# A change to a kernel

A Trainium2 kernel in raw Bass. Each change is traced through the code before it is run; then its result is given, and at the end why.

## The inputs

The reference program's inputs, by name, type and shape:

~~~text
x: float32 [128, 32, 512]
cond_128: float32 [128, 128]
fside_S_0: float32 [32]
L0_cond_W0: float32 [128, 128]
L0_cond_b0: float32 [128]
L0_cond_W1: float32 [128, 128]
L0_cond_b1: float32 [128]
L0_cond_W2: float32 [128, 8]
L0_cond_b2: float32 [8]
L0_cond_weight: float32 [8, 32, 32, 1]
L0_cond_bias_k: float32 [8, 32]
L0_ffn_A: float32 [4, 16, 512]
L0_ffn_B: float32 [4, 512, 16]
L0_ffn_Wr: float32 [4, 512]
L1_cond_weight: float32 [32, 8, 9]
L1_cond_c_weight: float32 [32, 128]
L1_ffn_w_gate: float32 [1376, 512]
L1_ffn_w_up: float32 [1376, 512]
L1_ffn_w_down: float32 [512, 1376]
~~~

## The kernel

This version passes the check below. Parts that the changes do not touch are left out, as marked.

~~~python
from contextlib import ExitStack
import numpy as np
import concourse.bass as bass
from concourse import mybir
ALU = mybir.AluOpType
ACT = mybir.ActivationFunctionType
AX = mybir.AxisListType
F32 = mybir.dt.float32
F16 = mybir.dt.float16
I32 = mybir.dt.int32
U16 = mybir.dt.uint16
RMAX = bass.bass_isa.ReduceOp.max
ds = bass.ds
P = 128
BATCH, CHAN, H = 128, 32, 512
TOK = BATCH * CHAN
TILES = TOK // P
# ... lines 18 to 20 left out
SUP = 4
KTAP, PAD = 9, 4
KUP = 64.0
KT = H // P
EXP_N, TOPK, RANK, MIX_K = 4, 2, 16, 8
ER = EXP_N * RANK
AWN = ER + EXP_N
SCALE = 16.0 / 4.0
INNER = 1376
MT = -(-INNER // P)
# ... lines 31 to 33 left out
CHUNKS = TOK // NC
HALF = TOK // 2
SPILLED = 5
DC, DT = 256, 2
DCHUNKS = TOK // DC
CH = MT * DC
BLK = 32
# ... lines 41 to 54 left out
    before = np.broadcast_to((j < e).astype(np.float32).reshape(1, -1), (P, EXP_N * EXP_N))
    after = np.broadcast_to((j > e).astype(np.float32).reshape(1, -1), (P, EXP_N * EXP_N))
# ... lines 57 to 61 left out
PE_AT = {n: i + 1 for i, n in enumerate(PE_SETUP)}
EV_AT = {n: i + 1 for i, n in enumerate(EV_SETUP)}
def pick1(ap, i):
    if isinstance(i, int):
        return ap[:, i]
    one = ap[:, ds(i, 1)]
    return one.rearrange("p a b -> p (a b)") if len(one.shape) == 3 else one.rearrange("p a b c -> p (a b) c")
class Chain:
    def __init__(self, eng, sem):
        self.eng, self.sem, self.base, self.n = eng, sem, 0, 0
# ... lines 72 to 85 left out
    def end(self, start, count, per):
        assert self.n == per, (self.n, per)
        self.base, self.n = start + count * per, 0
def build(nc, a, out):
    with ExitStack() as ctx:
        def sb(name, shape, dt):
            return ctx.enter_context(nc.sbuf_tensor("sb_" + name, shape, dt))
        def sem(name):
            return ctx.enter_context(nc.semaphore(name))
        def dram(name, shape):
            return nc.dram_tensor(name, shape, F32, kind="Internal").ap()
        KB = 1024
        WT = 8 * INNER_P * 2
        O_A, O_B, O_WG, O_WU = 0, 64 * KB, 128 * KB, 128 * KB + WT
# ... lines 100 to 117 left out
        xT = at(O_B, [8, TOK], F16)
# ... lines 119 to 123 left out
        OWN = [slice(0, P // 2), slice(P // 2, P)]
# ... lines 125 to 166 left out
        w2 = at(o + 3072, [1, MIX_K], F32)[:, 0]
        b2 = at(o + 3104, [1, MIX_K], F32)[:, 0]
        b01 = at(o + 3136, [1, 2], F32)[:, 0]
        side = at(o + 3144, [1, 1], F32)[:, 0]
        smx = at(o + 3148, [1, 4], F32)[:, 0]
        expv = at(o + 3164, [1, MIX_K], F32)[:, 0]
        att = at(o + 3196, [1, MIX_K], F32)[:, 0]
        biask = at(o + 3228, [1, CHAN], F32)[:, 0]
        attT = at(o + 3356, [1, P], F32)[:, 0]
        cw = at(o + 3868, [1, P], F32)[:, 0]
        cwT = at(o + 4380, [1, CHAN], F32)[:, 0]
        attexp = at(o + 4508, [TILES, MIX_K], F32)
        aw = at(o + 6144, [1, H], F32)[:, 0]
        bnat = at(o + 8192, [4, ER], F32)
        mixnat = at(o + 9216, [2, P], F32)
        def prep_buffers(region, o):
            return (view(region, o, [2, H], F32), view(region, o + 4 * KB, [2, H], F32),
                    view(region, o + 8 * KB, [2, 8 * P], F16), view(region, o + 12 * KB, [8, NB], F32))
        prep_a, prep_b = prep_buffers(wd_region, 0), prep_buffers(arena, O_A + 48 * KB)
        wbd = view(wd_region, 13 * KB, [2, KTAP, P // 2], F16)
        wdnat = at(O_A + 16 * KB, [KT, INNER], F32)
        xq = at(O_WU, [1, SUP * H], U16)[:, 0]
        xv = at(O_WU + 4 * KB, [2, SUP * H], F32)
        xhl = view(wd_region, 0, [2, 2, SUP * H], F16)
        gbuf = at(O_A, [2, TOK], F32)
        ubuf = at(O_A, [2, TOK], F32)
        graw = at(O_A + 32 * KB, [2, HALF], F32)
        gq = at(O_A + 48 * KB, [1, HALF], U16)[:, 0]
        sq = at(O_A + 52 * KB, [1, HALF], U16)[:, 0]
        sig = at(O_A + 56 * KB, [1, HALF], F32)[:, 0]
        nv = at(O_WG, [2, HALF], F32)
        R_OFF = O_B
        R_END = R_OFF + (MT - SPILLED) * TOK * 4
# ... lines 200 to 205 stand in the diff
        qu = at(O_A + 40 * KB, [2, HALF], U16)
        vg = at(O_A + 48 * KB, [1, HALF], F32)[:, 0]
        vu = (at(O_A + 56 * KB, [1, HALF], F32)[:, 0], at(R_END, [1, HALF], F32)[:, 0])
        assert R_END + HALF * 4 <= O_WU + WT
        o = O_A
        pd = at(o, [2, SPILLED * DC], F32)
        o += 2 * SPILLED * DC * 4
        qd = at(o, [1, CH], U16)[:, 0]
        o += CH * 2
        vd = at(o, [1, CH], F32)[:, 0]
        o += CH * 4
        hd = at(o, [2, 2 * CH], F16)
        o += 2 * CH * 4
        ob = at(o, [2, DT * H], F32)
        o += 2 * DT * H * 4
        otmp = at(o, [2, H], F32)
        o += 2 * H * 4
        assert o <= R_OFF
        x1b = at(R_END, [2, DT * H], F32)
        assert R_END + 2 * DT * H * 4 <= O_WU + WT
        cst = sb("cst", [P, C_END], F32)
        id16 = sb("id16", [P, P], F16)
        ones = sb("ones", [P, P], F32)
        ctxcol = sb("ctxcol", [P, TILES], F32)
        gS = sb("gS", [P, MT], F32)
        uS = sb("uS", [P, MT], F32)
        dS = sb("dS", [P, KT], F32)
        dR = sb("dR", [P, KT], F32)
        rS = sb("rS", [P, 2, 1], F32)
        rowv = sb("rowv", [P, H], F32)
        dgS = sb("dgS", [P, P], F32)
        st_hi = sb("st_hi", [P, 2 * MT], F32)
        st_lo = sb("st_lo", [P, 2 * MT], F32)
        st = sb("st", [P, 5, 2], F32)
        red = sb("red", [P, 5, 2], F32)
        rg = sb("rg", [P, 5, 16], F32)
        vm = sb("vm", [P, 4], F32)
        vmq = sb("vmq", [P, 2], U16)
        st2 = sb("st2", [P, 2], F32)
        ident = cst[:, C_ID:C_ID + P]
        bank = [ctx.enter_context(nc.psum_tensor(f"bank{i}", [P, 512], F32)) for i in range(8)]
        X, G, S, U, O = range(5)
        SC, INV, ZP, NSC, NINV, NZP = 0, 1, 2, 3, 4, 12
        def par(which, col):
# ... lines 250 to 257 stand in the diff
        s_wdn = sem("down_rows_loaded")
        s_pe = sem("setup_pe")
        s_ev = sem("setup_evacuated")
        s_act = sem("setup_act")
        s_wbd = sem("conv_weights_split")
        s_hi0 = sem("x1_high")
        s_lo0 = sem("x1_low")
        s_zero = sem("zeroed")
        s_none = sem("carries_waits")
        dch = sem("vector_steps")
        pch = sem("pool_steps")
        s_xin = sem("xin_loaded")
        s_xres = sem("xres_loaded")
        s_bd = sem("mix_ready")
        s_y0 = sem("y0_done")
        s_y0e = sem("y0_evacuated")
        s_ze = sem("z_evacuated")
        s_d4 = sem("logits_shifted")
        s_exp = sem("gates_exp")
        s_gm = sem("gated_mid")
        s_gt = sem("gated_mid_turned")
        s_gte = sem("gated_mid_copied")
        s_dl = sem("delta_done")
        s_x1 = sem("x1_ready")
        s_x1o = sem("x1_stored")
        s_cv = sem("conv_done")
        s_cve = sem("conv_evacuated")
        wn_in = [sem(f"wn_loaded{i}") for i in range(2)]
        wn_used = [sem(f"wn_used{i}") for i in range(2)]
        hl_ready = [sem(f"w_split{i}") for i in range(2)]
        hl_turned = [sem(f"w_turned{i}") for i in range(2)]
        wt_copied = [sem(f"w_copied{i}") for i in range(2)]
        s_mixn = sem("setup_loaded_pool")
        s_z1 = sem("z_tile_done")
        s_dg = sem("diagonal_ready")
        s_row = sem("row_scales_done")
        s_ob = sem("out_ready")
        s_st = sem("stats_ready")
        s_red = sem("range_reduced")
        s_par = sem("range_known")
        s_vm = sem("largest_gate")
        s_vma = sem("largest_gate_act")
        xq_q = sem("x_quantised")
        xq_v = sem("x_integer")
        xq_hi = sem("x_high")
        xq_lo = sem("x_low")
        xq_t = sem("x_turned")
        xq_ed = sem("x_turned_copied_dve")
        xq_ea = sem("x_turned_copied_act")
        g_mm = sem("gate_mm")
        g_ev = sem("gate_evacuated")
        g_st = [sem(f"gate_stored{i}") for i in range(2)]
        g_rd = sem("gate_reduced")
        u_mm = sem("up_mm")
        u_ev = sem("up_evacuated")
        u_st = [sem(f"up_stored{i}") for i in range(2)]
        u_rd = sem("up_reduced")
        s_gin = [sem(f"gate_loaded{i}") for i in range(2)]
        s_gq = sem("gate_quantised")
        s_nv = sem("gate_integer")
        s_sig = sem("sigmoid_done")
        s_sq = sem("sigmoid_quantised")
# ... lines 320 to 325 stand in the diff
        s_vg2 = sem("product_gate_integer")
        s_vu2 = sem("product_up_integer")
        s_po = sem("product_ready")
        s_pos = [sem(f"product_stored{i}") for i in range(2)]
        s_din = [sem(f"down_input_loaded{i}") for i in range(2)]
        s_dq = sem("down_quantised")
        s_dv = sem("down_integer")
        s_dhi = sem("down_high")
        s_dlo = sem("down_low")
        s_dmm = sem("down_mm")
        s_dev = sem("down_evacuated")
# ... lines 337 to 342 stand in the diff
        GATED_AFTER = 3
        TURN_AFTER = {t: 2 * (GROUPS - 1) + k for k, t in enumerate((0, 1, 2, 3, 5))}
        assert max(TURN_AFTER.values()) == MT - 1
        UNIT_AFTER = {5: 0, 7: 1}
        LAST_UNIT_AFTER = {2: 0, 4: 1}
        def settle_wait(eng, *waits):
            for s, v in waits:
                eng.wait_ge(s, v)
            eng.sem_inc(s_none, 1)
        MIX_STEPS = 14
        def mix(eng, E, pc, g):
            def part(k, dst, lo=0, n=P):
                rep = attrep[lo:lo + n, g * GT:(g + 1) * GT, k] if isinstance(g, int) else \
                    attrep[lo:lo + n, ds(g * GT, GT), k]
                s_ = [n, GT, CHAN]
                return E.tensor_tensor(dst, mixT[lo:lo + n, k].unsqueeze(1).broadcast_to(s_),
                                       rep.unsqueeze(2).broadcast_to(s_), ALU.mult)
            acc = mixacc[:, 0].rearrange("p (t o) -> p t o", t=GT)
            tmp = [mixtmp[:, j].rearrange("p (t o) -> p t o", t=GT) for j in range(2)]
            pc(part(0, acc))
            for k in range(1, MIX_K):
                pc.then(part(k, tmp[k % 2]))
                if k < MIX_K - 1:
                    pc(E.tensor_tensor(acc, acc, tmp[k % 2], ALU.add))
            pc.settle()
            if not isinstance(g, int):
                eng.wait_ge(s_y0, g * GT)
            for b in range(BPT):
                r = slice(CHAN * b, CHAN * (b + 1))
                E.tensor_tensor(mixbd[r, :, r], acc[r], tmp[(MIX_K - 1) % 2][r], ALU.add).then_inc(s_bd, 1)
            eng.wait_ge(s_bd, g * BPT + BPT)
        block = ctx.enter_context(nc.Block())
        @block.sync
        def _(sp):
# ... lines 377 to 401 left out
            with sp.Fori(0, GROUPS - 1) as g:
# ... lines 403 to 409 left out
                for s in range(2):
                    settle_wait(sp, (wn_used[s], g + 2))
# ... lines 412 to 422 left out
            for s in range(2):
                sp.sem_inc(g_st[s], 16)
            def load_units(m):
                settle_wait(sp, (wn_used[0], m + U0 + 1))
                sp.dma_start(wn[:, 0], wu_v[ds(m * P, P), :]).then_inc(wn_in[0], 16)
                settle_wait(sp, (wn_used[1], m + U1 + 1))
                sp.dma_start(wn3[:, 1], wd_v[:, :, ds(m * P, P)]).then_inc(wn_in[1], 16)
            def load_last_units():
                sp.wait_ge(wn_used[0], MT - 1 + U0 + 1)
                sp.dma_start(wn[0:LAST, 0], wu_v[(MT - 1) * P:INNER, :]).then_inc(wn_in[0], 16)
                sp.wait_ge(wn_used[1], MT - 1 + U1 + 1)
                sp.dma_start(wn3[:, 1, :, 0:LAST], wd_v[:, :, (MT - 1) * P:INNER]).then_inc(wn_in[1], 16)
            gd_v, ud_v, sd_v, od_v = (t.rearrange("m p t -> p m t") for t in (gd, ud, sd, od))
            def store_gate(m, slot):
                sp.wait_ge(g_ev, (m + 1) * CHUNKS + 4)
                sp.dma_start(pick1(gd_v, m), gbuf[:, slot]).then_inc(g_st[slot], 16)
            load_units(0)
            store_gate(0, 0)
            with sp.Fori(0, (MT - 3) // 2) as i:
                for s in range(2):
                    load_units(i * 2 + s + 1)
                    store_gate(i * 2 + s + 1, 1 - s)
            load_units(MT - 2)
            store_gate(MT - 2, 1)
            load_last_units()
            store_gate(MT - 1, 0)
            def load_gate(m, half):
                sp.wait_ge(s_gq, m * 2 + half - 1)
                sp.dma_start(graw[:, half], pick1(gd_v, m)[:, half * HALF:(half + 1) * HALF])\
                    .then_inc(s_gin[half], 16)
            def store_gated(m, half):
                settle_wait(sp, (s_pr, m * 2 + half + 1))
                sp.dma_start(pick1(sd_v, m)[:, half * HALF:(half + 1) * HALF], nv[:, half]).then_inc(s_pst[half], 16)
# ... lines 456 to 466 stand in the diff
                sp.wait_ge(g_st[s], 16 + 16 * N_SLOT[s])
                sp.sem_inc(u_st[1 - s], 16)
                sp.sem_inc(s_pst[s], 16)
            for half in range(2):
                sp.dma_start(graw[:, half], gd_v[:, 0, half * HALF:(half + 1) * HALF]).then_inc(s_gin[half], 16)
            load_gate(1, 0)
            store_gated(0, 0)
            store_up(0, 0)
# ... lines 475 to 511 stand in the diff
            def load_chunk(c, slot):
                src = od_v[:, :, c * DC:(c + 1) * DC] if isinstance(c, int) else od_v[:, :, ds(c * DC, DC)]
                sp.dma_start(pd[:, slot].rearrange("p (m t) -> p m t", m=SPILLED), src).then_inc(s_din[slot], 16)
            def load_x1(c, slot):
                sp.dma_start(x1b[:, slot].rearrange("p (i h) -> p i h", i=DT), rows_of(rows, c))\
                    .then_inc(s_x1i[slot], 16)
            def store_out(c, slot):
                settle_wait(sp, (s_ob, c * DT + DT))
                sp.dma_start(rows_of(out_v, c), ob[:, slot].rearrange("p (i h) -> p i h", i=DT))\
                    .then_inc(s_out[slot], 16)
            sp.wait_ge(s_pos[0], 16 + 16 * SPILLED)
            sp.wait_ge(s_pos[1], 16 + 16 * SPILLED)
            sp.wait_ge(s_q2u, 2 * MT)
            for c in range(2):
                load_chunk(c, c)
            sp.wait_ge(s_par, 5)
            for c in range(2):
                sp.sem_inc(s_out[c], 16)
                load_x1(c, c)
            with sp.Fori(0, (DCHUNKS - 2) // 2) as i:
                for s in range(2):
                    settle_wait(sp, (s_dq, i * 4 + s * 2 + 1))
                    load_chunk(i * 2 + s + 2, s)
                    store_out(i * 2 + s, s)
                    load_x1(i * 2 + s + 2, s)
            for c in (DCHUNKS - 2, DCHUNKS - 1):
                store_out(c, c % 2)
            for s in range(2):
                sp.wait_ge(s_out[s], 16 + 16 * (DCHUNKS // 2))
        @block.vector
        def _(dve):
            ch = Chain(dve, dch)
            V = nc.vector
# ... lines 545 to 560 left out
            dve.sem_inc(u_rd, 2)
# ... lines 562 to 609 left out
            def prep(buffers, u, slot, norm, clear=False, factor=None):
# ... lines 611 to 621 left out
                last = V.tensor_tensor(wi.rearrange("p (b k) -> p b k", k=BLK),
                                       w.rearrange("p (b k) -> p b k", k=BLK), b(wsc[:, 2]), ALU.mult)
                if clear:
                    ch.then(last)
                    pad = wn[LAST:P, 0] if slot == 0 else wn[:, 1].rearrange("p (t i) -> p t i", t=KT)[:, :, LAST:P]
                    last = V.memset(pad, 0.0)
                last.then_inc(wn_used[slot], 1)
                dve.wait_ge(wn_used[slot], u + 2)
                ch(V.tensor_scalar(wi, wi, MAGIC, MAGIC, ALU.add, ALU.subtract))
                if norm is not None:
                    ch.then(V.tensor_reduce(wsc[:, 4, 0:1], wsc[:, 1], AX.X, ALU.max))
                    power_of_two(wsc[:, 4, 1:2], wsc[:, 4, 0:1])
                    if factor is None:
# ... lines 635 to 661 left out
            def z_out(g):
                for h in range(2):
                    rows = aggb[:, 0, h * SUP + g * GT:h * SUP + g * GT + SUP] if isinstance(g, int) else \
# ... lines 665 to 703 left out
            def add_delta(g):
# ... lines 705 to 708 left out
                for s in range(2):
                    settle_wait(dve, (s_hi0, g * 4 + s * 2 + 2))
# ... lines 711 to 715 left out
            def y_range(g, part):
                lo, hi = PARTS[part]
                dve.wait_ge(s_cve, g * GT + hi + 2)
                v = y1[:, g * GT + lo:g * GT + hi] if isinstance(g, int) else y1[:, ds(g * GT + lo, hi - lo)]
                col = g * len(PARTS) + part
                col = slice(col, col + 1) if isinstance(g, int) else ds(col, 1)
# ... lines 722 to 729 left out
            with dve.Fori(0, GROUPS - 1) as g:
# ... lines 731 to 738 left out
            ch.end(start, GROUPS - 1, PER)
# ... lines 740 to 746 left out
            def known_range(which, n, k=None):
# ... lines 748 to 756 left out
                ch.then(V.tensor_scalar(r, red[:, which, :], 0.0, 1.0 if k is None else k, ALU.max, ALU.mult))
# ... lines 758 to 766 left out
                if k is not None:
# ... lines 768 to 774 left out
            def x_integer(c, s):
                dve.wait_ge(xq_q, c + 1)
                dve.wait_ge(xq_hi, c + 1)
                if not (isinstance(c, int) and c < 2):
# ... lines 779 to 784 left out
            def x_copy(c):
                for t in range(3):
                    dve.wait_ge(xq_t, c * SUP + t + 1 + 2 * SUP)
                    tile = c * SUP + t
                    dst = xT[:, :, tile * P:(tile + 1) * P] if isinstance(c, int) else xT[:, :, ds(tile * P, P)]
# ... lines 790 to 796 left out
            with dve.Fori(0, (CHUNKS - 2) // 2) as i:
# ... lines 798 to 805 left out
            def raw_range(m, half, buf, slot, ev, rd):
                dve.wait_ge(ev, m * CHUNKS + (half + 1) * CHUNKS // 2 + 4)
                col = m * 2 + half
                col = slice(col, col + 1) if isinstance(m, int) else ds(col, 1)
                v = buf[:, slot, half * HALF:(half + 1) * HALF]
                ch(V.tensor_reduce(st_hi[:, col], v, AX.X, ALU.max))
                last = V.tensor_reduce(st_lo[:, col], v, AX.X, ALU.min)
                if half == 0:
                    ch(last)
                else:
                    last.then_inc(rd, 1)
            def gate_range(m, slot):
                for half in range(2):
                    raw_range(m, half, gbuf, slot, g_ev, g_rd)
            def units(m, clear=False):
                prep(prep_b, m + U0, 0, uS[:, m:m + 1] if isinstance(m, int) else uS[:, ds(m, 1)], clear,
                     factor=par(X, SC))
                prep(prep_b, m + U1, 1, None, clear)
            gate_range(0, 0)
            start = ch.start()
            PER = 2 * (PREP_G + PREP_D + 3)
            with dve.Fori(0, (MT - 3) // 2) as i:
                ch.iteration(start, i, PER)
                for s in range(2):
                    units(i * 2 + s)
                    gate_range(i * 2 + s + 1, 1 - s)
            ch.end(start, (MT - 3) // 2, PER)
            units(MT - 3)
            gate_range(MT - 2, 1)
            units(MT - 2, clear=True)
            units(MT - 1)
            gate_range(MT - 1, 0)
            dve.wait_ge(g_rd, 2 + MT)
            known_range(G, 2 * MT)
            dve.sem_inc(s_par, 1)
            dve.wait_ge(s_vma, 1)
            V.tensor_scalar(vm[:, 0:1], vmq[:, 0:1], -1.0, par(G, ZP), ALU.mult, ALU.add).then_inc(s_vm, 1)
            dve.wait_ge(s_vma, 2)
# ... lines 844 to 874 stand in the diff
            def product(k, half, dst):
                n = k * 2 + half
                dve.wait_ge(s_q2g, n + 1)
                dve.wait_ge(s_po, n + 2)
                V.tensor_scalar(vg, qg[:, half], par(S, ZP), None, ALU.subtract).then_inc(s_vg2, 1)
                settle_wait(dve, (s_vg2, n + 1), (s_vu2, n + 1))
                V.tensor_tensor_reduce(dst, vg, vu[half], 1.0, st2[:, 1:2], ALU.mult, ALU.max,
                                       st2[:, 1:2]).then_inc(s_po, 1)
                dve.wait_ge(s_po, n + 3)
                col = slice(n, n + 1) if isinstance(n, int) else ds(n, 1)
                ch.then(V.tensor_reduce(st_lo[:, col], dst, AX.X, ALU.min))
            def keep(m, half):
                return pick1(kept, m - SPILLED)[:, half * HALF:(half + 1) * HALF]
            for k in range(2):
                for half in range(2):
                    product(k, half, keep(MT - 1 - k, half))
            start = ch.start()
            with dve.Fori(0, SPILLED) as m:
                ch.iteration(start, m, 2)
                for half in range(2):
                    settle_wait(dve, (s_pos[half], m * 16 + 16))
                    product(m + 2, half, prod[:, half])
            ch.end(start, SPILLED, 2)
            for half in range(2):
                dve.wait_ge(s_pos[half], 16 + 16 * SPILLED)
            for m in range(SPILLED, MT - 2):
                for half in range(2):
                    product(m + 2, half, keep(m, half))
            ch.then(V.tensor_tensor(vm[:, 3:4], par(S, SC), par(U, SC), ALU.mult))
            ch(V.tensor_reduce(st[:, O, 1:2], st_lo[:, 0:2 * MT], AX.X, ALU.min, negate=True))
            ch(V.tensor_scalar(st[:, O, 0:1], st2[:, 1:2], 1.0, None, ALU.mult))
            known_range(O, 0, k=vm[:, 3:4])
            dve.sem_inc(s_par, 1)
            def d_integer(c, s):
                settle_wait(dve, (s_dq, c * 2 + 2))
# ... lines 910 to 921 left out
            def d_room(pair, s):
                dve.wait_ge(s_x1i[s], pair * 16 + 16)
                dve.wait_ge(s_out[s], pair * 16 + 16)
# ... lines 925 to 931 left out
            with dve.Fori(0, (DCHUNKS - 2) // 2) as i:
# ... lines 933 to 942 left out
        def _(act):
# ... lines 944 to 955 left out
            act.sem_inc(u_ev, 4)
# ... lines 957 to 967 left out
            def copy_weights(u, slot, dst):
                settle_wait(act, (hl_turned[slot], u + 2))
                A.activation(dst, bank[4 + slot][:, :].bitcast(F16).rearrange("p (a b) -> p a b", a=8), ACT.Copy)\
                    .then_inc(wt_copied[slot], 1)
            def y0_out(g, between=None):
                for t in range(GT):
# ... lines 974 to 977 left out
                    if between is not None and t in (1, 3):
# ... lines 979 to 991 left out
            def conv_out(g, t):
                settle_wait(act, (s_cv, g * GT + t + 1))
                tile = g * GT + t
                bias = ctxcol[:, tile:tile + 1] if isinstance(g, int) else ctxcol[:, ds(tile, 1)]
                A.activation(pick1(y1, tile), bank[t % 2][:, :], ACT.Identity, bias=bias, scale=1.0 / KUP)\
# ... lines 997 to 1001 left out
            with act.Fori(0, GROUPS - 1) as g:
# ... lines 1003 to 1016 left out
            for t in range(GT):
                conv_out(GROUPS - 1, t)
                m = TURN_AFTER.get(t)
                if m is not None:
                    copy_weights(m // 2, m % 2, wgT[:, :, m * P:(m + 1) * P])
            def x_quant(c):
                settle_wait(act, (xq_v, c + 1))
                v = y1[:, c * SUP:(c + 1) * SUP] if isinstance(c, int) else y1[:, ds(c * SUP, SUP)]
# ... lines 1025 to 1030 left out
            def x_copy(c):
                settle_wait(act, (xq_t, c * SUP + SUP + 2 * SUP))
                tile = c * SUP + SUP - 1
                dst = xT[:, :, tile * P:(tile + 1) * P] if isinstance(c, int) else xT[:, :, ds(tile * P, P)]
                A.activation(dst, bank[7][:, :].bitcast(F16).rearrange("p (a b) -> p a b", a=8), ACT.Copy)\
                    .then_inc(xq_ea, 1)
            def first_gate_out(c, s):
                settle_wait(act, (g_mm, c + 1))
                dst = gbuf[:, 0, c * NC:(c + 1) * NC] if isinstance(c, int) else gbuf[:, 0, ds(c * NC, NC)]
# ... lines 1040 to 1050 left out
            with act.Fori(0, (CHUNKS - 4) // 2) as i:
# ... lines 1052 to 1060 left out
            x_copy(CHUNKS - 1)
            for c in range(CHUNKS - 3, CHUNKS):
                first_gate_out(c, c % 2)
            def raw_out(pair, m, slot, c, buf, place, mm, ev, rd, stored, scale):
                if c == 0:
                    act.wait_ge(stored[slot], pair * 16 + 16)
                    act.wait_ge(rd, m + 1)
                settle_wait(act, (mm, m * CHUNKS + c + 1))
                col = scale[:, m:m + 1] if isinstance(m, int) else scale[:, ds(m, 1)]
                A.activation(buf[:, place, c * NC:(c + 1) * NC], bank[c % 4][:, :], ACT.Copy, scale=col)\
                    .then_inc(ev, 1)
            def copy_unit(m, slot):
                if slot == 0:
                    copy_weights(m + U0, 0, wuT[:, :, m * P:(m + 1) * P] if isinstance(m, int) else
                                 wuT[:, :, ds(m * P, P)])
                else:
                    copy_weights(m + U1, 1, wdT8[:, m] if isinstance(m, int) else
                                 wdT8[:, ds(m, 1)].rearrange("p a b c -> p (a b) c"))
            def gate_step(pair, slot):
                m = pair * 2 + slot
                for c in range(CHUNKS):
                    raw_out(pair, m, slot, c, gbuf, slot, g_mm, g_ev, g_rd, g_st, gS)
                    if c in UNIT_AFTER:
                        copy_unit(m - 1, UNIT_AFTER[c])
            with act.Fori(0, (MT - 1) // 2) as i:
                gate_step(i, 1)
                gate_step(i + 1, 0)
            def gate_quant(m, half):
                n = m * 2 + half
                act.wait_ge(s_gin[half], m * 16 + 16)
                act.wait_ge(s_nv, n + 1)
                A.activation(gq, graw[:, half], ACT.Identity, bias=par(G, ZP), scale=par(G, INV)).then_inc(s_gq, 1)
            def gate_sigmoid(m, half):
                n = m * 2 + half
# ... lines 1095 to 1105 stand in the diff
                            act.wait_ge(s_par, 2)
                            A.activation(vmq[:, 0:1], par(G, 5), ACT.Identity, bias=par(G, ZP), scale=par(G, INV))\
                                .then_inc(s_vma, 1)
                            act.wait_ge(s_vm, 1)
                            A.activation(vm[:, 1:2], vm[:, 0:1], ACT.Sigmoid, scale=par(G, NSC)).then_inc(s_vma, 1)
                            for s in range(2):
                                act.wait_ge(g_st[s], 16 + 16 * N_SLOT[s])
                    elif c == 1:
                        gate_quant(m - 1, 1)
                    elif c == 3:
                        gate_sigmoid(m - 1, 1)
                    if c == 5:
                        gate_quant(m, 0)
                    if c == 7:
# ... lines 1120 to 1130 stand in the diff
                A.activation(qg[:, half], gate, ACT.Identity, bias=par(S, ZP), scale=par(S, NINV)).then_inc(s_q2g, 1)
                A.activation(qu[:, half], up, ACT.Identity, bias=par(U, ZP), scale=par(U, INV)).then_inc(s_q2u, 1)
                settle_wait(act, (s_q2u, n + 1))
                A.activation(vu[half], qu[:, half], ACT.Identity, bias=par(U, NZP)).then_inc(s_vu2, 1)
            act.wait_ge(s_par, 4)
            for half in range(2):
                factors(0, half, nv[:, half], ubuf[:, 1, half * HALF:(half + 1) * HALF])
# ... lines 1138 to 1147 stand in the diff
                    c = i * 2 + s
                    act.wait_ge(s_din[s], i * 16 + 16)
                    act.wait_ge(s_dv, c + 1)
                    A.activation(qd[:, 0:SPILLED * DC], pd[:, s], ACT.Identity, bias=par(O, ZP), scale=par(O, INV))\
                        .then_inc(s_dq, 1)
                    A.activation(qd[:, SPILLED * DC:].rearrange("p (m t) -> p m t", t=DC), kept[:, :, ds(c * DC, DC)],
                                 ACT.Identity, bias=par(O, ZP), scale=par(O, INV)).then_inc(s_dq, 1)
                    act.wait_ge(s_dv, c + 2)
                    act.wait_ge(s_dmm, c * DT + DT)
                    A.activation(hd[:, s, 0:CH], vd, ACT.Copy).then_inc(s_dhi, 1)
        @block.gpsimd
        def _(pool):
            G_ = nc.gpsimd
            pc = Chain(pool, pch)
            def load(dst, src, signal):
                pool.dma_start(dst, src).then_inc(signal, 16)
            load(cw[0:CHAN, :], a["L1_cond_c_weight"], s_mixn)
            mix_v = a["L0_cond_weight"].rearrange("k o i a -> (k o) (i a)").rearrange("(t p) i -> p t i", p=P)
            for j in range(BPT):
                load(mixnat[:, :, CHAN * j:CHAN * (j + 1)], mix_v, s_mixn)
                load(side[CHAN * j:CHAN * (j + 1), :], a["fside_S_0"].rearrange("(p a) -> p a", a=1), s_mixn)
            pool.wait_ge(s_bd, BPT)
            start = pc.start()
            with pool.Fori(0, GROUPS - 1) as i:
                pc.iteration(start, i, MIX_STEPS)
                mix(pool, G_, pc, i + 1)
            pc.end(start, GROUPS - 1, MIX_STEPS)
            for which in (X, G, S, U, O):
                pool.wait_ge(s_st, which + 1)
                G_.partition_all_reduce(red[:, which, :], st[:, which, :], P, RMAX).then_inc(s_red, 1)
        @block.tensor
        def _(pe):
            T = nc.tensor
            for s in range(2):
# ... lines 1182 to 1190 left out
            for t in range(KT):
                last = T.transpose(bank[1][:, t * AWN:(t + 1) * AWN], aw[0:AWN, t * P:(t + 1) * P],
                                   cst[0:AWN, C_ID:C_ID + AWN])
            last.then_inc(s_pe, 1)
            for t in range(4):
                last = T.transpose(bank[2][0:ER, t * P:(t + 1) * P], bnat[:, t], ident)
            last.then_inc(s_pe, 1)
            for t in range(2):
                last = T.transpose(bank[3][:, t * P:(t + 1) * P], mixnat[:, t], ident)
            last.then_inc(s_pe, 1)
# ... lines 1201 to 1212 left out
            for b in range(BPT):
                last = T.matmul(bank[1][CHAN * b:CHAN * (b + 1), 0:TILES], biask[0:MIX_K, :], attT_v[:, b],
                                start=True, stop=True)
            last.then_inc(s_pe, 1)
            condT_v = condT.rearrange("d (t b) -> d b t", b=BPT)
            for b in range(BPT):
                last = T.matmul(bank[2][CHAN * b:CHAN * (b + 1), 0:TILES], cwT, condT_v[:, b], start=True, stop=True)
            last.then_inc(s_pe, 1)
# ... lines 1221 to 1223 left out
            for t in range(KT):
                last = T.matmul(bank[4][:, 0:AWN], ones[:, :], awT[:, t], start=(t == 0), stop=(t == KT - 1))
            last.then_inc(s_pe, 1)
            def turn(wsp, u, slot):
                pe.wait_ge(hl_ready[slot], u + 1)
                pe.wait_ge(wt_copied[slot], u + 1)
                for b in range(8):
                    last = T.transpose(b16(4 + slot)[:, b * P:(b + 1) * P], wsp[:, slot, b * P:(b + 1) * P], id16[:, :])
                last.then_inc(hl_turned[slot], 1)
            pe.wait_ge(s_ev, EV_AT["sumaw"])
            def y0(g, t):
                pe.wait_ge(s_y0e, g * GT + t + 1)
                for k in range(KT):
                    last = T.matmul(bank[t % 2][:, k * P:(k + 1) * P], xin[:, t, k * P:(k + 1) * P], mixbd[:, t],
                                    start=True, stop=True)
                last.then_inc(s_y0, 1)
            def z(g, t):
                pe.wait_ge(s_y0e, g * GT + t + 3)
                for k in range(KT):
                    last = T.matmul(bank[2 + t // SUP][:, (t % SUP) * AWN:(t % SUP + 1) * AWN],
                                    y0T[:, t % 2, k * P:(k + 1) * P], awT[:, k], start=(k == 0), stop=(k == KT - 1))
                last.then_inc(s_z1, 1)
            def mixed(g):
                pe.wait_ge(s_bd, g * BPT + BPT)
                pe.wait_ge(s_xin, g * 16 + 16)
                if not isinstance(g, int):
# ... lines 1250 to 1256 left out
            def turn_gated(g):
                if isinstance(g, int):
                    pe.wait_ge(s_gm, g + 1)
                else:
                    settle_wait(pe, (s_gm, g + 1), (wt_copied[0], g), (wt_copied[1], g))
                for h in range(2):
                    for t in range(SUP):
                        last = T.transpose(bank[4 + h][0:ER, t * P:(t + 1) * P], gmid[:, h * SUP + t], ident)
                    last.then_inc(s_gt, 1)
# ... lines 1266 to 1272 left out
            def convolve(g, t):
# ... lines 1274 to 1276 left out
                for k in range(KTAP):
# ... lines 1278 to 1280 left out
                    for i in range(2):
                        last = T.matmul(bank[t % 2][OWN[i], :], wbd[OWN[i], 1, k], xpair[i][OWN[i], t, k:k + H],
                                        start=False, stop=(k == KTAP - 1))
                last.then_inc(s_cv, 1)
# ... lines 1285 to 1287 left out
            with pe.Fori(0, GROUPS - 1) as g:
# ... lines 1289 to 1299 left out
            for t in range(GT):
                convolve(GROUPS - 1, t)
                m = TURN_AFTER.get(t)
                if m is not None:
                    turn(prep_a[2], m // 2, m % 2)
            def x_turn(c, s):
                pe.wait_ge(xq_lo, c + 1)
                for t in range(SUP):
# ... lines 1308 to 1311 left out
                    for b in range(8):
                        src = xhl[:, s, b // KT, t * H + (b % KT) * P:t * H + (b % KT + 1) * P]
                        last = T.transpose(b16(4 + t)[:, b * P:(b + 1) * P], src, id16[:, :])
                    last.then_inc(xq_t, 1)
            pe.wait_ge(wt_copied[0], U0 + 1)
            pe.wait_ge(wt_copied[1], U1 + 1)
            def product(w, m, rhs_of, dst):
                n = 0
                for k in range(KT):
                    for wh, xh in ((0, 0), (0, 1), (1, 0)):
                        blk = wh * KT + k
                        lhs = w[:, blk, m * P:(m + 1) * P] if isinstance(m, int) else w[:, blk, ds(m * P, P)]
                        last = T.matmul(dst, lhs, rhs_of(xh * KT + k), start=(n == 0), stop=(n == 3 * KT - 1))
                        n += 1
                return last
            def first_gate(c, s):
                settle_wait(pe, (xq_ed, c * 3 + 6), (xq_ea, c + 2), (g_ev, c + 3))
                product(wgT, 0, lambda b: xT[:, b, c * NC:(c + 1) * NC] if isinstance(c, int) else
# ... lines 1330 to 1332 left out
            with pe.Fori(0, (CHUNKS - 2) // 2) as i:
# ... lines 1334 to 1339 left out
            def project(m, w, mm, ev, unit=None, after=UNIT_AFTER):
                for c in range(CHUNKS):
                    pe.wait_ge(ev, m * CHUNKS + c + 1)
                    product(w, m, lambda b: xT[:, b, c * NC:(c + 1) * NC], bank[c % 4][:, :]).then_inc(mm, 1)
                    if unit is not None and c in after:
# ... lines 1345 to 1347 left out
            with pe.Fori(0, MT - 1) as i:
                project(i + 1, wgT, g_mm, g_ev, i)
            pe.wait_ge(g_ev, MT * CHUNKS + 4)
            project(0, wuT, u_mm, u_ev, MT - 1, LAST_UNIT_AFTER)
            pe.wait_ge(wt_copied[0], U0 + MT + 1)
            with pe.Fori(0, MT - 1) as i:
                project(i + 1, wuT, u_mm, u_ev)
# ... lines 1355 to 1359 left out
            def down(c, s):
                pe.wait_ge(s_dlo, c + 1)
                for t in range(DT):
                    pe.wait_ge(s_dev, c * DT + t + 1)
                    n = 0
                    for m in range(MT):
                        for vh, wh in ((0, 0), (0, 1), (1, 0)):
                            o_ = vh * CH + m * DC + t * P
                            last = T.matmul(bank[s * DT + t][:, :], hd[:, s, o_:o_ + P], wdT[:, m, wh],
                                            start=(n == 0), stop=(n == 3 * MT - 1))
                            n += 1
                    last.then_inc(s_dmm, 1)
            pe.wait_ge(u_ev, MT * CHUNKS + 4)
            with pe.Fori(0, DCHUNKS // 2) as i:
# ... lines 1374 to 1391 left out
~~~

## The check

Each version is built for the chip and then run in the instruction-level simulator with its race detector on. The run must end, and the outputs must be finite and agree with the reference within bounds. A version can fail by a data race, a semaphore race, a deadlock, NaN or inf, wrong values, a read of memory that it has not written, or a refusal by the build. The simulator fills memory that was never written with NaN and refuses most reads of bytes that still belong to an earlier tile.

## Change 1, to the kernel above

~~~diff
--- before.py
+++ after.py
@@ -200,6 +200,7 @@
         kept = at(R_OFF, [MT - SPILLED, TOK], F32)
         pin = at(O_A, [2, HALF], F32)
         uin = at(O_A + 16 * KB, [2, HALF], F32)
+        pin0, uin0 = (kept[:, i].rearrange("p (a b) -> p a b", a=2) for i in (1, 2))
         pin9 = kept[:, 3].rearrange("p (a b) -> p a b", a=2)
         prod = kept[:, 0].rearrange("p (a b) -> p a b", a=2)
         qg = at(O_A + 32 * KB, [2, HALF], U16)
@@ -250,8 +251,8 @@
             return rg[:, which, col:col + 1]
         x1d = dram("x1_rows", (TOK, H))
         gd = dram("gate_raw", (MT, P, TOK))
-        ud = dram("up_raw", (MT, P, TOK))
-        sd = dram("gated_raw", (MT, P, TOK))
+        ud = dram("up_raw", (MT - 2, P, TOK))
+        sd = dram("gated_raw", (MT - 1, P, TOK))
         od = dram("product_raw", (SPILLED, P, TOK))
         s_load = sem("setup_loaded")
         s_wk = sem("conv_weights_loaded")
@@ -320,6 +321,7 @@
         s_pr = sem("gated_ready")
         s_pst = [sem(f"gated_stored{i}") for i in range(2)]
         s_p9 = sem("late_gate_product_loaded")
+        s_pin0 = [sem(f"first_product_inputs_loaded{i}") for i in range(2)]
         s_pin = [sem(f"product_inputs_loaded{i}") for i in range(2)]
         s_q2g = sem("product_gate_quantised")
         s_q2u = sem("product_up_quantised")
@@ -337,6 +339,7 @@
         s_x1i = [sem(f"x1_loaded{i}") for i in range(2)]
         s_out = [sem(f"out_stored{i}") for i in range(2)]
         N_SMALL = 15
+        N_UP = (MT // 2, (MT - 2) // 2)
         N_SLOT = ((MT + 1) // 2, MT // 2)
         U0, U1 = N_SLOT
         PAIR_AFTER = {5: 0, 6: 1}
@@ -456,11 +459,10 @@
             def store_up(m, slot):
                 sp.wait_ge(u_ev, (m + 1) * CHUNKS + 4)
                 sp.dma_start(pick1(ud_v, m), ubuf[:, 1 - slot]).then_inc(u_st[slot], 16)
-            def up_step(m, slot, last=False):
+            def up_step(m, slot):
                 load_gate(m, 1)
                 store_gated(m - 1, 1)
-                if not last:
-                    load_gate(m + 1, 0)
+                load_gate(m + 1, 0)
                 store_gated(m, 0)
                 store_up(m, slot)
             for s in (1, 0):
@@ -475,37 +477,43 @@
             with sp.Fori(0, (MT - 3) // 2) as i:
                 for s in range(2):
                     up_step(i * 2 + s + 1, 1 - s)
-            up_step(MT - 2, 1)
-            up_step(MT - 1, 0, last=True)
-            store_gated(MT - 1, 1)
+            load_gate(MT - 2, 1)
+            store_gated(MT - 3, 1)
+            load_gate(MT - 1, 0)
+            store_gated(MT - 2, 0)
+            load_gate(MT - 1, 1)
+            store_gated(MT - 2, 1)
             for s in range(2):
-                sp.wait_ge(u_st[s], 16 + 16 * N_SLOT[s])
-                sp.wait_ge(s_pst[s], 16 + 16 * MT)
+                sp.wait_ge(u_st[s], 16 + 16 * N_UP[s])
+                sp.wait_ge(s_pst[s], 16 + 16 * (MT - 1))
                 sp.sem_inc(s_pos[s], 16)
             sp.wait_ge(u_ev, MT * CHUNKS + 4)
             for half in range(2):
                 sp.dma_start(pin9[:, half], sd_v[:, MT - 2, half * HALF:(half + 1) * HALF]).then_inc(s_p9, 16)
-            def load_factors(k, half):
-                m = k - 2
-                sp.wait_ge(s_q2u, k * 2 + half - 1)
-                sp.dma_start(pin[:, half], pick1(sd_v, m)[:, half * HALF:(half + 1) * HALF])\
-                    .then_inc(s_pin[half], 16)
-                sp.dma_start(uin[:, half], pick1(ud_v, m)[:, half * HALF:(half + 1) * HALF])\
-                    .then_inc(s_pin[half], 16)
+            def load_factors(m, half, gate, up, loaded):
+                sp.dma_start(gate[:, half], pick1(sd_v, m)[:, half * HALF:(half + 1) * HALF])\
+                    .then_inc(loaded[half], 16)
+                sp.dma_start(up[:, half], pick1(ud_v, m)[:, half * HALF:(half + 1) * HALF])\
+                    .then_inc(loaded[half], 16)
             def store_product(m, half):
                 settle_wait(sp, (s_po, (m + 2) * 2 + half + 3))
                 sp.dma_start(pick1(od_v, m)[:, half * HALF:(half + 1) * HALF], prod[:, half])\
                     .then_inc(s_pos[half], 16)
             for half in range(2):
-                load_factors(2, half)
+                load_factors(0, half, pin0, uin0, s_pin0)
+            for half in range(2):
+                sp.wait_ge(s_q2u, 3 + half)
+                load_factors(1, half, pin, uin, s_pin)
             with sp.Fori(0, SPILLED) as m:
                 for half in range(2):
-                    load_factors(m + 3, half)
+                    store_product(m, half)
                 for half in range(2):
-                    store_product(m, half)
-            with sp.Fori(0, MT - 3 - SPILLED) as i:
+                    settle_wait(sp, (s_q2u, m * 2 + half + 7))
+                    load_factors(m + 2, half, pin, uin, s_pin)
+            with sp.Fori(SPILLED, MT - 4) as m:
                 for half in range(2):
-                    load_factors(i + SPILLED + 3, half)
+                    settle_wait(sp, (s_q2u, m * 2 + half + 7))
+                    load_factors(m + 2, half, pin, uin, s_pin)
             out_v = out.rearrange("(t b) o h -> (b o) t h", b=BPT)
             def rows_of(v, c):
                 return v[:, c * DT:(c + 1) * DT] if isinstance(c, int) else v[:, ds(c * DT, DT)]
@@ -844,31 +852,38 @@
             ch.then(V.tensor_scalar(vmq[:, 1:2], vm[:, 1:2], SIG_ONE, None, ALU.mult))
             ch.then(V.tensor_tensor(vm[:, 2:3], vm[:, 0:1], vmq[:, 1:2], ALU.mult))
             ch.then(V.tensor_scalar(st[:, S, 0:1], vm[:, 2:3], -1.0, None, ALU.mult))
-            def gated(m, half, m_up, half_up, place):
+            def gated(m, half, beside=None):
                 n = m * 2 + half
                 dve.wait_ge(s_gq, n + 1)
                 dve.wait_ge(s_pst[half], m * 16 + 16)
                 V.tensor_scalar(nv[:, half], gq, -1.0, par(G, ZP), ALU.mult, ALU.add).then_inc(s_nv, 1)
-                raw_range(m_up, half_up, ubuf, place, u_ev, u_rd)
+                if beside is not None:
+                    m_up, half_up, place = beside
+                    raw_range(m_up, half_up, ubuf, place, u_ev, u_rd)
                 dve.wait_ge(s_sig, n + 1)
                 V.tensor_scalar(sq, sig, SIG_ONE, None, ALU.mult).then_inc(s_sq, 1)
                 settle_wait(dve, (s_sq, n + 2))
                 V.tensor_tensor_reduce(nv[:, half], nv[:, half], sq, 1.0, st2[:, 0:1], ALU.mult, ALU.max,
                                        st2[:, 0:1]).then_inc(s_pr, 1)
-            gated(0, 0, 0, 0, 1)
+            gated(0, 0, (0, 0, 1))
             start = ch.start()
-            with dve.Fori(0, (MT - 1) // 2) as i:
+            with dve.Fori(0, (MT - 3) // 2) as i:
                 ch.iteration(start, i, 6)
                 for s in range(2):
                     m = i * 2 + s + 1
-                    gated(m - 1, 1, m - 1, 1, 1 - s)
-                    gated(m, 0, m, 0, s)
-            ch.end(start, (MT - 1) // 2, 6)
-            gated(MT - 1, 1, MT - 1, 1, 1)
+                    gated(m - 1, 1, (m - 1, 1, 1 - s))
+                    gated(m, 0, (m, 0, s))
+            ch.end(start, (MT - 3) // 2, 6)
+            gated(MT - 3, 1, (MT - 3, 1, 1))
+            gated(MT - 2, 0, (MT - 2, 0, 0))
+            gated(MT - 2, 1, (MT - 2, 1, 0))
+            gated(MT - 1, 0, (MT - 1, 0, 1))
+            gated(MT - 1, 1)
             dve.wait_ge(s_pr, 2 * MT)
             ch(V.tensor_scalar(st[:, S, 1:2], st2[:, 0:1], 1.0, None, ALU.mult))
             ch.then(V.tensor_scalar(vm[:, 3:4], par(G, SC), 1.0 / SIG_ONE, None, ALU.mult))
             known_range(S, 0, k=vm[:, 3:4])
+            raw_range(MT - 1, 1, ubuf, 1, u_ev, u_rd)
             dve.wait_ge(u_rd, 2 + MT)
             known_range(U, 2 * MT)
             dve.sem_inc(s_par, 2)
@@ -1095,11 +1110,19 @@
                 act.wait_ge(s_nv, n + 2)
                 act.wait_ge(s_sq, n + 1)
                 A.activation(sig, nv[:, half], ACT.Sigmoid, scale=par(G, NSC)).then_inc(s_sig, 1)
-            def up_step(pair, slot):
+            def up_step(pair, slot, last=False):
                 m = pair * 2 + slot
                 for c in range(CHUNKS):
                     raw_out(pair, m, slot, c, ubuf, 1 - slot, u_mm, u_ev, u_rd, u_st, uS)
-                    if isinstance(m, int):
+                    if last:
+                        for h, (quantise, sigmoid) in enumerate(((0, 1), (2, 4), (5, 6))):
+                            at_ = (m - 1, 1) if h == 0 else (m, h - 1)
+                            if c == quantise:
+                                gate_quant(*at_)
+                            if c == sigmoid:
+                                gate_sigmoid(*at_)
+                        continue
+                    if isinstance(m, int) and m == 0:
                         if c in LAST_UNIT_AFTER:
                             copy_unit(MT - 1, LAST_UNIT_AFTER[c])
                         if c == 5:
@@ -1120,11 +1143,11 @@
                         gate_sigmoid(m, 0)
             act.wait_ge(g_rd, 2 + MT - 1)
             up_step(0, 0)
-            with act.Fori(0, (MT - 1) // 2) as i:
+            with act.Fori(0, (MT - 3) // 2) as i:
                 up_step(i, 1)
                 up_step(i + 1, 0)
-            gate_quant(MT - 1, 1)
-            gate_sigmoid(MT - 1, 1)
+            up_step((MT - 2) // 2, 1)
+            up_step((MT - 1) // 2, 0, last=True)
             def factors(k, half, gate, up):
                 n = k * 2 + half
                 settle_wait(act, (s_po, n + 1))
@@ -1138,10 +1161,13 @@
             act.wait_ge(s_p9, 32)
             for half in range(2):
                 factors(1, half, pin9[:, half], ubuf[:, 0, half * HALF:(half + 1) * HALF])
-            with act.Fori(0, MT - 2) as i:
+            for half in range(2):
+                act.wait_ge(s_pin0[half], 32)
+                factors(2, half, pin0[:, half], uin0[:, half])
+            with act.Fori(0, MT - 3) as i:
                 for half in range(2):
                     act.wait_ge(s_pin[half], i * 32 + 32)
-                    factors(i + 2, half, pin[:, half], uin[:, half])
+                    factors(i + 3, half, pin[:, half], uin[:, half])
             act.wait_ge(s_par, 5)
             with act.Fori(0, DCHUNKS // 2) as i:
                 for s in range(2):
~~~

### Trace

1. The hunks in order.
 - `pin0, uin0` are new views on `kept[1]` and `kept[2]`.
 - `ud` shrinks to MT-2 tiles and `sd` to MT-1.
 - `s_pin0` is a new semaphore pair. `N_UP` is a new count.
 - SP `up_step` loses `last`. The SP tail drops the stores of up tiles 9, 10 and gated tile 10.
 - `load_factors` is re-signed. SP's product loops now store before loading, and the second runs `Fori(SPILLED, MT - 4)`.
 - DVE `gated` takes an optional `beside`. Its loop is one trip shorter with the tail unrolled, and the last `raw_range` moves after `known_range(S, ...)`.
 - ACT `up_step` gains `last`, which moves the gate work for m=10 to other chunks.
 - ACT `factors(2)` reads `pin0/uin0`, and its loop runs MT-3 trips.

2. Constants. MT = 11, HALF = 2048, SPILLED = 5, and N_SLOT = (6, 5). CHUNKS = 8, as the chunk cases 0..7 imply. N_UP = (5, 4). Up tiles 0..8 are stored: slot 0 takes 0,2,4,6,8 (five) and slot 1 takes 1,3,5,7 (four), which agrees.

3. Are `ud` and `sd` still indexed in bounds? `store_up` covers m=0, then i*2+s+1 for i=0..3, so 1..8. That is nine tiles, 0..8. `store_gated` reaches tile 9, so ten tiles. The loads read `sd` 0..8 plus tile MT-2 = 9 through `pin9`, and `ud` 0..8. All are in bounds and every tile read was stored. Gated tile 10 stays in `nv`, and up tiles 10 and 9 stay in `ubuf[:, 1]` and `ubuf[:, 0]`, where `factors(0)` and `factors(1)` read them. `place = 1 - slot` gives 1 for m=10 and 0 for m=9, which matches.

4. Does ACT's `raw_out` still meet its `stored` waits once stores are removed? For m=9, `u_st[1] >= 4*16+16` = 80: `sem_inc` 16 plus four stores = 80. For m=10, `u_st[0] >= 96`: 16 plus five = 96. The SP tail waits `16 + 16 * N_UP[s]` = 96 and 80, and `s_pst >= 176` against 16 plus ten stores. All are reachable exactly.

5. SP tail order: load_gate(9,1) waits `s_gq` 18, store_gated(8,1) waits `s_pr` 18, load_gate(10,0) waits `s_gq` 19, store_gated(9,0) waits `s_pr` 19, load_gate(10,1) waits `s_gq` 20, store_gated(9,1) waits `s_pr` 20. Each `graw[half]` load needs the quantise of the same half one tile earlier, which is count 2m+half-1. This closes.

6. Could the moved gate work on ACT deadlock with DVE and SP?
 - For m=9 (int, not 0) the `elif` arms run: quant(8,1) at c=1, sigmoid(8,1) at c=3, quant(9,0) at c=5, sigmoid(9,0) at c=7.
 - For m=10, c=0: `raw_out` needs `u_rd >= 11`, which is 2 plus tiles 0..8. `raw_range(8,1)` sits in `gated(8,1)`, fed at m=9. Then quant(9,1) waits `s_gin[1] >= 160` and `s_nv >= 20`, which `gated(9,0)` supplies.
 - c=1: sigmoid(9,1), n=19, waits `s_nv` 21 and `s_sq` 20. Both come from DVE work already fed.
 - c=2: quant(10,0) waits `s_nv` 21 and `s_gin[0]` 176. load_gate(10,0) needs only `s_gq` 19 after store_gated(8,1).
 - c=4: sigmoid(10,0) waits `s_nv` 22, for which DVE needs `s_gq` 21 and `s_pst[0] >= 176`, meaning store (9,0). It also waits `s_sq` 21, from gated(9,1), whose `raw_range(9,1)` wants `u_ev` 84, reached at the end of m=9.

7. Continuing. `gated(10,0)` runs `raw_range(10,0)`, wanting `u_ev >= 88`: 4 plus 80 plus four chunks of m=10, so c=3 done. ACT reaches c=4 without waiting for that range. c=5: quant(10,1) waits `s_nv` 22, supplied, and load_gate(10,1). c=6: sigmoid(10,1) waits `s_nv` 23, where DVE first finishes gated(10,0) (sigmoid given at c=4), then needs `s_pst[1] >= 176`, the store of (9,1) that SP issues after `s_pr` 20. `s_sq >= 22` comes from gated(10,0). This is why the last `raw_range(10,1)`, which needs `u_ev` 92, must not sit inside `gated(10,1)` before work ACT needs; its placement after is harmless. There is no cycle: chunk 7 follows c=6 without depending on DVE.

8. Are the single buffers `gq`, `sq`, `sig` safe at the tighter spacing? A `gq` rewrite waits `s_nv` n+1, a `sig` rewrite waits `s_sq` n+1, and the `sq` rewrite waits `s_sig` n+1, behind a sigmoid that waited `s_nv` n+2, which DVE raises after the previous `sq` reader. The Trainium skill states that DVE is strict FIFO but warns that a read-after-write on it needs a semaphore. The `sq` read has one (`settle_wait(dve, (s_sq, n + 2))`). `st2` is carried from the previous reduce, which precedes the `sq` op whose completion is awaited. The `nv` read-after-write passes through ACT (`s_nv` to `s_sig`). Dropping `beside` removes no wait these rest on.

9. Chain counts: per pass two half-1 ranges (one `ch` each) and two half-0 ranges (two each) make 6, matching `ch.end(start, (MT - 3) // 2, 6)`. Loop trips: i=0..3, m=1..8; the tail does (8,1) place 1, (9,0) place 0, (9,1) place 0, (10,0) place 1, and the later (10,1) place 1. Gated calls total 22, so `s_pr >= 22` is met. `u_rd >= 13` = 2+11 is met after the moved range, before `known_range(U, ...)` needs column 21. The body of `known_range` is partly left out; the printed call order S then U matches the pool loop.

10. Whose bytes do `pin0` and `uin0` cover? `kept` starts at 64 KB with 16 KB per tile, so `kept[1]` is 80-96 KB and `kept[2]` 96-112 KB, both inside `xT` (64-128 KB). Can PE still read `xT`? SP has passed `wait_ge(u_ev, MT * CHUNKS + 4)` = 92, so ACT evacuated every up chunk and all those matmuls are finished. The source stores are complete by the full `u_st` and `s_pst` waits. ACT waits `s_pin0[half] >= 32`, both 16s. Next writers: `product(8)` and `product(9)` into `kept[1]`, `kept[2]`. Each first waits `s_q2g` 17 or more, after `factors(2)` on the FIFO ACT. This closes.

11. Is `pin/uin` reload order right? `pin` half 0 covers `ubuf[:, 0]` half 0, read by factors(1,0), n=2, so `s_q2u` 3. `uin` half 0 covers `ubuf[:, 1]` half 0, read earlier. The wait `3 + half` fits; old stores from `ubuf` are awaited. In the loop at m=0, tile 2 replaces tile 1, read by factors(3), n=6+half, count 7+half = `m*2+half+7`. At m=4, tile 6 waits 15+half; at m=6, tile 8 waits 19+half, factors(9). Tiles are 1, then 2..6, then 7, 8: eight pairs for ACT's `MT - 3` = 8 trips. Both increments of one pair are consumed before the next pair is issued, so the skill's warning about two DMAs on one semaphore is respected.

12. Can store-before-load hang? At m=0 SP waits `s_po` 7 and 8, product(2), fed by `pin0`; its `s_pos` wait of 16 is already met. At m=1 it waits product(3), fed by tile 1 loaded before the loop. At m=2 it waits product(4), fed by tile 2 loaded at m=0. So loads run one tile ahead. At m=4, product(6) uses tile 4 loaded at m=2. The final `s_pos` 96 and `s_q2u` 22 are reached.

13. Operands: `pin0` rearranges `[P, 4096]` into `[P, 2, 2048]`, a contiguous SBUF view legal for DMA and ACT. `factors(2)` gets plain ints. Two extra semaphores are small against the 256 on the core, of which some are reserved.

14. No fault was found. The riskiest new access is the load into `pin0/uin0` over `xT`; it closes on `sp.wait_ge(u_ev, MT * CHUNKS + 4)`. The second risk, the c=0..6 interleave in the last ACT step, resolves with exact counts. The forecast is a pass, with slight doubt for the omitted lines.

Verdict before the run: it passes the check (chance of passing: 90 in 100).

### Result

The version passed the check.

## Why change 1 passed

A near version failed with a semaphore race:

~~~text
SemaphoreRace: Activation (I-3370) waits for semaphore $176 product_inputs_loaded0 >= 32, which can be met by SP (I-368) (incremented it to 16), SP (I-369) (incremented it to 32) and also by SP (I-373) (incremented it to 48), SP (I-374) (incremented it to 64): on hardware the wait may pass after either.
~~~

From that version to this one (the hunks that bear on the fault; one other is left out):

~~~diff
--- before.py
+++ after.py
@@ -322,4 +322,5 @@
         s_pst = [sem(f"gated_stored{i}") for i in range(2)]
         s_p9 = sem("late_gate_product_loaded")
+        s_pin0 = [sem(f"first_product_inputs_loaded{i}") for i in range(2)]
         s_pin = [sem(f"product_inputs_loaded{i}") for i in range(2)]
         s_q2g = sem("product_gate_quantised")
@@ -490,7 +491,9 @@
             for half in range(2):
                 sp.dma_start(pin9[:, half], sd_v[:, MT - 2, half * HALF:(half + 1) * HALF]).then_inc(s_p9, 16)
-            def load_factors(m, half, gate, up):
-                sp.dma_start(gate[:, half], pick1(sd_v, m)[:, half * HALF:(half + 1) * HALF]).then_inc(s_pin[half], 16)
-                sp.dma_start(up[:, half], pick1(ud_v, m)[:, half * HALF:(half + 1) * HALF]).then_inc(s_pin[half], 16)
+            def load_factors(m, half, gate, up, loaded):
+                sp.dma_start(gate[:, half], pick1(sd_v, m)[:, half * HALF:(half + 1) * HALF])\
+                    .then_inc(loaded[half], 16)
+                sp.dma_start(up[:, half], pick1(ud_v, m)[:, half * HALF:(half + 1) * HALF])\
+                    .then_inc(loaded[half], 16)
             def store_product(m, half):
                 settle_wait(sp, (s_po, (m + 2) * 2 + half + 3))
@@ -498,8 +501,8 @@
                     .then_inc(s_pos[half], 16)
             for half in range(2):
-                load_factors(0, half, pin0, uin0)
+                load_factors(0, half, pin0, uin0, s_pin0)
             for half in range(2):
                 sp.wait_ge(s_q2u, 3 + half)
-                load_factors(1, half, pin, uin)
+                load_factors(1, half, pin, uin, s_pin)
             with sp.Fori(0, SPILLED) as m:
                 for half in range(2):
@@ -1160,9 +1163,9 @@
                 factors(1, half, pin9[:, half], ubuf[:, 0, half * HALF:(half + 1) * HALF])
             for half in range(2):
-                act.wait_ge(s_pin[half], 32)
+                act.wait_ge(s_pin0[half], 32)
                 factors(2, half, pin0[:, half], uin0[:, half])
             with act.Fori(0, MT - 3) as i:
                 for half in range(2):
-                    act.wait_ge(s_pin[half], i * 32 + 64)
+                    act.wait_ge(s_pin[half], i * 32 + 32)
                     factors(i + 3, half, pin[:, half], uin[:, half])
             act.wait_ge(s_par, 5)
~~~

The place most likely to break was the hand-over from the first input pair to the second. `load_factors(1, half, pin, uin, s_pin)` waits only for `s_q2u >= 3 + half`, which `factors(1, half)` raises. ACT's wait for tile 0 comes later, in front of `factors(2, half, ...)`, so both pairs can be in flight at once.

In the near version both pairs incremented `s_pin`. The message names the result: the wait `product_inputs_loaded0 >= 32` can be met by I-368 and I-369 (to 16 and 32) or by I-373 and I-374 (to 48 and 64). The differing lines give tile 0 its own `s_pin0` and lower the loop's wait from `i * 32 + 64` to `i * 32 + 32`.

Later pairs may share `s_pin`. The load at m=0 waits for `s_q2u >= 7 + half`, raised by `factors(3, half)`, and ACT issues that only after its wait of 32 on `s_pin[half]`. The same link holds for each later m.

The deciding rule is in the message and in the Trainium skill's DMA page: two DMAs in flight on one semaphore can fill each other's count, since each engine's increment arrives separately. Here the two agree. The near version's behaviour on a chip was not run.

The trace in hindsight. The forecast was right. Step 11 decided it: "Both increments of one pair are consumed before the next pair is issued", with step 10 noting the separate wait `s_pin0[half] >= 32`; that tiles 0 and 1 can be in flight together was not spelled out.

Step 7 is false in one reason: the last `raw_range(10,1)` "must not sit inside `gated(10,1)` before work ACT needs". Inside `gated`, the range stands after the increment to `s_nv` 23, and `s_sq` 22 comes from `gated(10,0)`; ACT could reach chunk 7 anyway, so no cycle follows.

Step 9 leaned on the left-out body of `known_range`, and steps 6, 7 and 12 on initial counts set in left-out lines; the pass settles these for the simulator.

To carry over. When an extra set of buffers lets one more pair of loads be issued ahead, check whether the new load is ordered after the consumer's wait for the earlier pair, or after the increments that this wait counts; if it is ordered after neither, a wait that counts the earlier pair alone needs the two pairs on separate semaphores.
